# A change to a kernel

A Trainium2 kernel in raw Bass. Each change is traced through the code before it is run; then its result is given, and at the end why.

## The inputs

From the reference program:

~~~python
kernel_name = 'mk_cond_seq_d4_seqx_r4_4664d1'
~~~

The reference program's inputs, by name, type and shape:

~~~text
x: float32 [16, 256, 256]
condB_dt: float32 [16]
itok_B_0_15: int32 [16]
condB_t: float32 [16]
itok_B_34_63: int32 [16]
fside_Bx16xSxS_0: float32 [16, 16, 256, 256]
mask_Bx1xSxS_bk0: bool [16, 1, 256, 256]
L0_cond_A_grid: float32 [2, 256, 256]
L0_cond_B_grid: float32 [3, 256, 256]
L1_cond_down_W: float32 [64, 256]
L1_cond_down_b: float32 [64]
L1_cond_up_W: float32 [256, 64]
L1_cond_up_b: float32 [256]
L1_cond_expert_W: float32 [16, 64, 64]
L1_cond_expert_b: float32 [16, 64]
L1_cond_domain_emb: float32 [16, 64]
L1_cond_ln_gamma: float32 [256]
L1_cond_ln_beta: float32 [256]
L2_cond_W1: float32 [128, 512]
L2_cond_b1: float32 [512]
L2_cond_W2: float32 [512, 512]
L2_cond_b2: float32 [512]
L2_cond_Wsc: float32 [512, 256]
L2_cond_bsc: float32 [256]
L2_cond_Wsh: float32 [512, 256]
L2_cond_bsh: float32 [256]
L2_cond_gamma: float32 [256, 256]
L2_cond_beta: float32 [256, 256]
L2_cond_W_in: float32 [256, 256]
L2_cond_b_in: float32 [256]
L2_cond_W_out: float32 [256, 256]
L2_cond_b_out: float32 [256]
L3_cond_W_ada: float32 [256, 512]
L3_cond_b_ada: float32 [512]
L3_cond_Wq: float32 [256, 256]
L3_cond_bq: float32 [256]
L3_cond_Wk: float32 [256, 256]
L3_cond_bk: float32 [256]
L3_cond_Wv: float32 [256, 256]
L3_cond_bv: float32 [256]
L3_cond_Wo: float32 [256, 256]
L3_cond_bo: float32 [256]
L3_cond_W1: float32 [256, 1024]
L3_cond_b1: float32 [1024]
L3_cond_W2: float32 [1024, 256]
L3_cond_b2: float32 [256]
L3_cond_g2: float32 [256]
L3_cond_beta2: float32 [256]
~~~

## The kernel

This version passes the check below. Parts that the changes do not touch are left out, as marked.

~~~python
from contextlib import ExitStack
import numpy as np
import concourse.bass as bass
from concourse import mybir
ALU = mybir.AluOpType
ACT = mybir.ActivationFunctionType
AXX = mybir.AxisListType.X
F32 = mybir.dt.float32
BF16 = mybir.dt.bfloat16
I32 = mybir.dt.int32
U8 = mybir.dt.uint8
P = 128
B, S, D = 16, 256, 256
PAIRS = B // 2
H, DH = 16, 16
A, E = 64, 16
EROW = 32
FF = 1024
FB = FF // P
C4 = 512
NC = 8
EPS = 1e-5
NEG = -1.0e30
BIG = 3.0e38
PAIR_W = 3 * DH
BATCH = 4
TILE = 32
CH = 2
NCH = 2 * H // CH
RING = 4
HALO = 32
LEAD = 1
HEADS = 2 * H
Q_PART = [2, 1, 0, 1, 0, 0]
K_PART = [0, 1, 2, 0, 1, 0]
Q_PLACE = [2 - part for part in Q_PART]
STACK_RUNS = [(0, 3), (3, 2), (5, 1)]
STACK = len(Q_PART) * DH
MAGIC = 12582912.0
# ... lines 40 to 43 left out
LAG_T, LAG_V = 2, 3
SLOTS = HEADS
TICKS = 4
HEAD_AT = {"scores": 0, "turn_p": 0, "times_v": 0.25, "finish_ctx": 0, "bias_and_max": 0, "copy_pt": 0, "exps": 0,
           "masks": 0}
AT = {"x4": (27.75, 46.25), "ctx_spread": (19.5, 40.5), "ctx": (19.75, 36.25), "ctx_scale": (19.5, 36.25),
# ... lines 50 to 64 left out
AT_FIRST = {"s_gelu": (3.25, 3.25), "s_sin": (0.25, 0.25), "s_se": (2.75, 2.75), "s_trig": (3.5, 3.5), "s_onehot": (4, 4),
# ... lines 66 to 69 left out
            "x1": (5.75, 12), "relu": (4.25, 7), "x1_turn": (4.75, 16.5), "x1T": (5, 7.25), "res1": (5.75, 13.75),
            "down": (6.25, 16.75), "hid": (5.75, 7.5), "expert": (6.5, 17.5), "expT": (6.5, 7.75), "up": (8.5, 18),
            "xs": (6.75, 15.5), "inv0": (10.25, 16), "x2": (7.25, 15.75), "stat0": (8, 22), "avg0": (9.25, 25),
            "var0": (10.25, 24), "inv1": (10.75, 31.5), "x2_turn": (12, 25), "aff0": (11.75, 24.5),
            "x2b": (13.5, 34.5), "y0": (6.75, 30.5), "w_in": (16, 28.75), "z": (13.25, 27.5), "avg1": (17, 29.5),
            "var1": (14.75, 30), "inv2": (15.75, 35.75), "aff1": (15, 32), "y1": (8, 32), "w_out": (20.5, 34.5),
            "x3": (18.5, 35), "inv3": (20.25, 43.5), "xn3": (20.5, 37.75), "x3_turn": (22.5, 38.25), "x4T": (22, 38),
            "q": (22.5, 40), "qf": (28, 39.75), "q_split": (22.25, 40.25), "q_out": (28, 40.75), "k": (22.5, 40.75),
            "kf": (28, 40.5), "k_split": (22.25, 41), "k_out": (29, 42.75), "v": (28.5, 43.25), "V": (25.75, 44)}
AT_LAST = {"ctx_spread": (23.25, 35.25), "ctx": (20.5, 41.25), "ctx_scale": (20.5, 38.5), "wo": (22, 46),
           "x5": (22, 48.5), "inv5": (33.75, 45), "hn": (23.75, 53), "hn_turn": (24.25, 50.5), "hT": (23.5, 40),
           "x5b": (37.25, 73), "w1": ((25.75, 26, 27.5, 29.25), (51.75, 54.75, 59.5, 71.5)),
           "h1": ((24.75, 25.5, 27.25, 29), (47.5, 47.75, 54.25, 54.75)),
           "ff": ((24.25, 26.5, 29.5, 30.5), (54.5, 54.5, 58.25, 65)),
           "w2": ((31.25, 37, 47, 48.25), (67, 73.25, 75.75, 77.5)), "out": (55.25, 70), "store": (57, 68.75)}
SP_AT = {"front": (0, 7), "stacks": (1, 2, 9, 11), "mask": 6, "rows": (12, 3)}
END = 2 * SLOTS
STEPS = FB // 2
GROUP = 8
GROUPS = HEADS // GROUP
BATCHES = HEADS // BATCH
ORDER = [0, 2, 4, 6, 1, 3, 5, 7]
PR = 2
SIG = 1.702
WARM = {"begin": 50, "s_h2": 6, ("down", 0): 2, ("expert", 0): 2, ("up", 0): 2, ("avg0", 0): 4, ("w_in", 0): 10,
        ("w_out", 0): 6, ("x3_turn", 0): 14, ("q", 0): 3}
def wait_alone(eng, sem, value):
    eng.wait_ge(sem, value)
    eng.nop(nofuse=True)
def window(ap, offset, dims):
    first = list(ap.ap[0])
    return bass.AP(ap.tensor, ap.offset + offset, [first] + [list(d) for d in dims])
def adapter_to_attention_kernel(nc, i, out):
    with ExitStack() as keep:
        def sb(name, shape, dt=F32):
            return keep.enter_context(nc.sbuf_tensor(name, shape, dt))
        def sem(name):
            return keep.enter_context(nc.semaphore(name))
        ident = sb("ident", [P, P])
# ... lines 109 to 124 left out
        wq, wk, wv, wo = (sb(n, [P, 2, D]) for n in ("wq", "wk", "wv", "wo"))
# ... lines 126 to 136 left out
        rows_dram = nc.dram_tensor("rows_dram", [B, 2 * D], F32, kind="Internal").ap()
        eb = sb("eb", [P, B])
        dt_row = sb("dt_row", [P, B])
        sel_dram = nc.dram_tensor("sel_dram", [B, A, A], F32, kind="Internal").ap()
        part_dram = nc.dram_tensor("part_dram", [2, 2, 3, D, S], BF16, kind="Internal").ap()
# ... lines 142 to 158 left out
        F = sb("F", [P, 4, D])
        bufs = sb("front", [P, 2, 9, 2, D])
        p_a0, p_b0, p_b1, p_b2, p_u, p_w, X1, X3, x1 = ([bufs[:, b, n] for b in range(2)] for n in range(9))
# ... lines 162 to 184 left out
        V = sb("V", [P, 4, H // 2, PAIR_W])
# ... lines 186 to 190 left out
        PT = sb("PT", [P, BATCH, 2, S])
        rsum = sb("rsum", [P, GROUPS, 2, GROUP])
        rinv = sb("rinv", [P, GROUPS, 2, GROUP])
        tanh = sb("tanh", [P, 2 * S])
        ctxU = sb("ctxU", [P, 2, 2 * S])
        ctxT = sb("ctxT", [P, 2, 2 * S])
        spread = tanh
        rows = tanh[0:B, :]
        h2_raw = tanh[:, 0:P]
        cond_raw = tanh[:, P:3 * P]
        x5 = sb("x5", [P, 4, D])
        x5b = x5
        end_ffT = qs[:, 0:H * S].bitcast(F32).rearrange("p (f n) -> p f n", f=FB)
        etab = qs[0:EROW + 1, :].bitcast(F32)
        sel = ks[:, 0:4 * 512].bitcast(F32)
        cW1 = PT[:, 0, :, :].rearrange("p c s -> p (c s)")
        gA1, halfA = (PT[:, n, :, :] for n in (1, 2))
        cW2 = ffT[:, :, :].rearrange("p (c x) s -> p c (x s)", x=2)
        cWsc = x5
        cWsh = ctxU[:, :, :].rearrange("p c (x s) -> p (c x) s", x=2)
        cWada = ctxT
        stats = sb("stats", [P, 4, 6])
# ... lines 213 to 223 left out
        G, SP_, TP = (keep.enter_context(nc.psum_tensor(n, [P, 2, 512], F32))
                      for n in ("G", "scores_ps", "PT_ps"))
        CP, FP = (keep.enter_context(nc.psum_tensor(n, [P, 512], F32)) for n in ("ctx_ps", "ff_ps"))
        Gt = G[:, :, :].rearrange("p c (t n) -> p (c t) n", t=2)
        GF = [G[:, b, :].rearrange("p (c s) -> p c s", c=2) for b in range(2)]
        Ft = FP[:, :].rearrange("p (t n) -> p t n", t=2)
        SB, TB = ([x[:, b, :].rearrange("p (t n) -> p t n", t=2) for b in range(2)] for x in (SP_, TP))
        END_W1 = [TB[0], TB[1], SB[1], GF[0]]
        END_W2 = [GF[1][:, 0, :], SB[0][:, 1, :]]
# ... lines 233 to 260 left out
        mstat_ok, mstat_mm, mstat_read, affine_ok, y_ok, var_ok, rstd_ok, stored = (
            [sem(f"{n}{b}") for b in range(2)]
            for n in ("mstat_ok", "mstat_mm", "mstat_read", "affine_ok", "y_ok", "var_ok", "rstd_ok", "stored"))
        back_var_ok, back_rstd_ok = sem("back_var_ok"), sem("back_rstd_ok")
        part_written = [[sem(f"{n}_written{b}") for b in range(2)] for n in "qk"]
        stack_loaded = [sem(f"stack_loaded{n}") for n in range(4)]
        mask_ok, identb_ok = sem("mask_ok"), sem("identb_ok")
        score_mm, biased, prob_ok, pt_tr, pt_ok, pv_mm, ctx_ok = (
            sem(n) for n in ("score_mm", "biased", "prob_ok", "pt_tr", "pt_ok", "pv_mm", "ctx_ok"))
        ctx_tr, spread_ok, ctxT_ok, wo_mm, x5_ok, hn_ok, hn_tr, hT_ok = (
            sem(n) for n in ("ctx_tr", "spread_ok", "ctxT_ok", "wo_mm", "x5_ok", "hn_ok", "hn_tr", "hT_ok"))
        x5b_ok, w1_mm, tanh_ok, ff_ok, w2_mm, out_ok = (
            sem(n) for n in ("x5b_ok", "w1_mm", "tanh_ok", "ff_ok", "w2_mm", "out_ok"))
        done = {n: sem(f"{n}_links") for n in ("front", "back")}
        x_in = i["x"].rearrange("(i b) (c p) y -> i p (b c) y", b=2, p=P)
        x_out = out.rearrange("(i b) (c p) y -> i p (b c) y", b=2, p=P)
        mask_in = i["mask_Bx1xSxS_bk0"].rearrange("(i b) o (c p) k -> i p (b o c) k", b=2, p=P)
        side_in = i["fside_Bx16xSxS_0"].rearrange("(i b) h (c p) k -> i p (b h c) k", b=2, p=P)
        sel_in = sel_dram.rearrange("b a o -> a b o")
        sel_out = sel_dram.rearrange("b a o -> b (a o)").rearrange("b (k t x) -> t b k x", k=2, t=4)
        part_out = part_dram.rearrange("w b j (c p) n -> w b p j c n", p=P)
        part_in = part_dram.rearrange("w b j (d h) n -> w b (j d) h n", h=H)
        def mat(name):
            return i[name].rearrange("(c p) n -> p c n", p=P)
        def grid(name, m):
            return i[name][m].rearrange("(c p) y -> p c y", p=P)
        def bc(ap, n):
            return window(ap, 0, [[0, n], list(ap.ap[1])])
        block = keep.enter_context(nc.Block())
        def ends(j, b):
            return j == PAIRS - 1 and b == 1
        def bank(step, j, b, m=0):
            if not ends(j, b):
                return Ft
            return END_W1[m] if step == "w1" else {"ctx": GF[0], "wo": GF[1], "hn": SB[0]}[step]
        def k_bank(j, b):
            return Ft if j == 0 and b == 0 else GF[b]
        def ff_at(j, b):
            return end_ffT if ends(j, b) else ffT
        def tanh_at(j, b, m):
            if not ends(j, b):
                return tanh[:, :]
            return bias[:, m % RING, 0:2, :].rearrange("p q k -> p (q k)")
        def ticks(count):
            return [n / TICKS for n in range(count * TICKS)]
        def run(eng, heads, front, back):
            def head(j, n, with_back):
                for name, part in heads.items():
                    if n % 1 == HEAD_AT[name]:
                        part(j, int(n), with_back)
            def turn(j, first=False, second=False, last=False):
                for n in ticks(SLOTS):
                    head(j, n, not first)
                    if not first and not second:
                        back(j - 2, n + 2 * SLOTS)
                    if not first:
                        back(j - 1, n + SLOTS)
                    back(j, n)
                    front(j, n + SLOTS)
                    if not last:
                        front(j + 1, n)
            for n in ticks(SLOTS):
                front(0, n)
            turn(0, first=True)
            turn(1, second=True)
            for j in range(2, PAIRS - 1):
                turn(j)
            turn(PAIRS - 1, last=True)
            for n in ticks(END):
                head(PAIRS - 1, n + HEADS, True)
                back(PAIRS - 2, n + 2 * SLOTS)
                back(PAIRS - 1, n + SLOTS)
        def slot(step, j, b):
            return (AT_FIRST if j == 0 and step in AT_FIRST else AT_LAST if j == PAIRS - 1 and step in AT_LAST else AT)[step][b]
        def seqs(step, j, n):
            return [b for b in range(2) if slot(step, j, b) == n]
        def once(step, j, n):
            return j == 0 and AT_FIRST[step][0] == n
        def pieces(step, j, n):
            return [(b, m) for b in range(2) for m in range(len(slot(step, j, b))) if slot(step, j, b)[m] == n]
        def later(j):
            return j > 0
        def head_at(n):
            b, slot = divmod(n, H)
            return b, slot // GROUP * GROUP + ORDER[slot % GROUP]
        def lagged(j, n, lag, with_back):
            if n >= lag:
                return (j, n - lag) if n - lag < HEADS else None
            return (j - 1, n - lag + HEADS) if with_back else None
        class Links:
            def __init__(self, eng, name):
                self.eng, self.name, self.n = eng, name, 0
            def __call__(self, ins, alone=False):
                self.n += 1
                ins.then_inc(done[self.name], 1)
                if alone:
                    wait_alone(self.eng, done[self.name], self.n)
                else:
                    self.eng.wait_ge(done[self.name], self.n)
        @block.sync
        def _(sp):
            def load_front(j, b):
                sp.dma_start(F[:, 2 * b:2 * b + 2, :], x_in[j, :, 2 * b:2 * b + 2, :]).then_inc(f_loaded[b], 16)
            def load_rows(j, b):
                seq = 2 * j + b
                sp.dma_start(ada[:, :], rows_dram[seq:seq + 1, :].partition_broadcast(P)).then_inc(ada_loaded[b], 16)
            def load_mask(j):
                sp.dma_start(mask_raw[:, :, :], mask_in[j]).then_inc(mask_loaded, 16)
            def load_stacks(j, b, g):
                mine = slice(g * GROUP, (g + 1) * GROUP)
                for w, order in enumerate((Q_PLACE, K_PART)):
                    if g == 0:
                        wait_alone(sp, part_written[w][b], (j + 1) * 16)
                    for s, count in STACK_RUNS:
                        src = part_in[w, b, order[s] * DH:(order[s] + count) * DH, mine]
                        sp.dma_start(stacks[w][s * DH:(s + count) * DH, b, mine, :], src
                                     ).then_inc(stack_loaded[2 * b + g], 16)
            def turn(j, first, last):
                for c in range(NCH):
                    for b in range(2):
                        if c == SP_AT["front"][b] and not last:
                            wait_alone(sp, x1_pre, LEAD + 2 * j + b + 1)
                            load_front(j + 1, b)
                        for g in range(2):
                            if c == SP_AT["stacks"][2 * b + g]:
                                if not first:
                                    wait_alone(sp, score_mm, (j - 1) * HEADS + b * H + (g + 1) * GROUP)
                                load_stacks(j, b, g)
                    if c == SP_AT["rows"][1]:
# ... lines 390 to 455 left out
        def _(pool):
            def next_mask(j, b):
                pool.wait_ge(mask_loaded, (j + 1) * 16)
                if later(j):
                    pool.wait_ge(score_mm, (j - 1) * HEADS + (b + 1) * H)
                pool.nop(nofuse=True)
                half = slice(2 * b, 2 * b + 2)
                nc.gpsimd.tensor_scalar(mask_add[:, half, :], mask_raw[:, half, :], NEG, None, ALU.mult).then_inc(mask_ok, 1)
            def inv_std(v, r, v_ok, r_ok, count):
                pool.wait_ge(v_ok, count)
                nc.gpsimd.tensor_tensor(r, v, half_neg[:, 0:r.shape[1]], ALU.pow).then_inc(r_ok, 1)
            def front(j, n):
                def inv(b, m, k):
                    inv_std(var[:, b, 0:m], rstd[:, b, 0:m], var_ok[b], rstd_ok[b], 4 * j + k + 1)
                for b in seqs("prods_p", j, n):
                    pool.wait_ge(f_loaded[b], (j + 1) * 16)
                    if later(j):
                        pool.wait_ge(part_written[0][b], j * 16)
                        pool.wait_ge(part_written[1][b], j * 16)
                    else:
                        pool.wait_ge(gA0_in, 16)
                        pool.wait_ge(gB1_in, 16)
                    for dst, g in ((p_a0, gA0), (p_b1, gB1)):
                        nc.gpsimd.tensor_tensor(dst[b], F[:, 2 * b:2 * b + 2, :], g[:, :, :],
                                                ALU.mult).then_inc(prods, 1)
                if once("s_fill", j, n):
                    nc.gpsimd.memset(V[:, :, :, :], 0.0).then_inc(ones_set, 1)
                    nc.gpsimd.tensor_copy(identb[:, :], ident[:, :]).then_inc(identb_ok, 1)
                if once("s_mask", j, n):
                    next_mask(0, 0)
                    next_mask(0, 1)
                for b in seqs("res1", j, n):
                    if not later(j):
                        pool.wait_ge(adapter_loaded, 6 * 16)
                    pool.wait_ge(x1_ok, 2 * j + b + 1)
                    nc.gpsimd.tensor_tensor(res1[b], x1[b], bc(up_b[:, :], 2), ALU.add).then_inc(res1_ok, 1)
                for b in seqs("inv0", j, n):
                    inv(b, 2, 0)
                for b in seqs("inv1", j, n):
                    inv(b, 1, 1)
                for b in seqs("x2b", j, n):
                    if not later(j):
                        pool.wait_ge(film_loaded, 4 * 16)
                    pool.wait_ge(x2_ok, 2 * j + b + 1)
                    nc.gpsimd.tensor_tensor(x2b[b], x2[b], bc(b_out[:, :], 2), ALU.add).then_inc(x2b_ok, 1)
                for b in seqs("inv2", j, n):
                    inv(b, 1, 2)
                for b in seqs("inv3", j, n):
                    inv(b, 2, 3)
                for b in seqs("x4", j, n):
                    half = x4[:, 2 * b:2 * b + 2, :]
                    pool.wait_ge(ada_loaded[b], (j + 1) * 16)
                    pool.wait_ge(xn3_ok, 2 * j + b + 1)
                    if later(j):
                        pool.wait_ge(x5_ok, 2 * (j - 1) + b + 1)
                    nc.gpsimd.tensor_tensor(half, xn3[b], bc(ada[:, 0:D], 2), ALU.mult).then_inc(x4_ok, 1)
                    pool.wait_ge(x4_ok, 2 * (2 * j + b) + 1)
                    nc.gpsimd.tensor_tensor(half, half, bc(ada[:, D:2 * D], 2), ALU.add).then_inc(x4_ok, 1)
            def back(j, n):
                for b in seqs("ctx_spread", j, n):
                    pool.wait_ge(ctx_ok, LEAD + GROUPS * j + GROUPS // 2 * (b + 1))
                    if b or later(j):
                        pool.wait_ge(ff_ok, (2 * j + b) * STEPS)
                    pool.nop(nofuse=True)
                    nc.gpsimd.tensor_copy(spread[:, :], window(rinv[:, 2 * b, :, :], 0, [[1, 4 * GROUP], [0, DH]])
                                          ).then_inc(spread_ok, 1)
                for b in seqs("inv5", j, n):
                    inv_std(back_var[:, 2 * b:2 * b + 2, 0], back_rstd[:, 2 * b:2 * b + 2, 0], back_var_ok,
                            back_rstd_ok, 2 * j + b + 1)
                for b in seqs("x5b", j, n):
                    if not later(j):
                        pool.wait_ge(back_loaded, 7 * 16)
                    pool.wait_ge(hn_ok, 2 * j + b + 1)
                    half = slice(2 * b, 2 * b + 2)
                    nc.gpsimd.tensor_tensor(x5b[:, half, :], x5[:, half, :], bc(b2[:, :], 2), ALU.add).then_inc(x5b_ok, 1)
            def masks(j, n, with_back):
                last = j == PAIRS - 1
                if n == AT["mask"][0] and not last and n < SLOTS:
                    next_mask(j + 1, 0)
                if n == AT["mask"][1] and with_back:
                    next_mask(j, 1)
            nc.gpsimd.memset(ident[:, :], 0.0).then_inc(idn, 1)
            pool.wait_ge(idn, 1)
            nc.gpsimd.affine_select(out=ident[:, :], in_=ident[:, :], compare_op=ALU.not_equal, fill=1.0,
                                    base=0, pattern=[[-1, P]], channel_multiplier=1).then_inc(const_set, 1)
            nc.gpsimd.memset(mean_mat[:, :], 1.0 / P).then_inc(const_set, 1)
            nc.gpsimd.memset(half_neg[:, :], -0.5).then_inc(const_set, 1)
            nc.gpsimd.memset(zero_eps[:, 0:1], 0.0).then_inc(const_set, 1)
            nc.gpsimd.memset(zero_eps[:, 1:2], EPS).then_inc(const_set, 1)
            pool.wait_ge(const_set, 5)
            run(pool, {"masks": masks}, front, back)
        @block.vector
        def _(dve):
            link, link_b = Links(dve, "front"), Links(dve, "back")
            def row_stats(link, src, st, m, v, v_ok):
                tiles = src.shape[1]
                for t in range(tiles):
                    ins = nc.vector.bn_stats(out=st[:, t, :], in_=src[:, t, :])
                link(ins, alone=True)
                for t in range(tiles):
                    ins = nc.vector.bn_aggr(out=m[:, t, :], in_=st[:, t, :])
                link(ins)
                nc.vector.tensor_scalar(v, m[:, :, 1], EPS, None, ALU.add).then_inc(v_ok, 1)
            def row_norm(dst, src, m, r):
                for t in range(src.shape[1]):
                    ins = nc.vector.tensor_scalar(dst[:, t, :], src[:, t, :], m[:, t, 0:1], r[:, t:t + 1],
                                                  ALU.subtract, ALU.mult)
                return ins
            def whole_stats(link, b, x):
                for c in range(2):
                    ins = nc.vector.bn_stats(out=stats[:, 2 * b + c, :], in_=x[:, c, :])
                link(ins, alone=True)
                link(nc.vector.bn_aggr(out=ms[:, b, :], in_=stats[:, 2 * b:2 * b + 2, :].rearrange("p c n -> p (c n)")))
                mean, square = ms[:, b, 0:1], ms[:, b, 1:2]
                nc.vector.scalar_tensor_tensor(out=square, in0=mean, scalar=mean, in1=square,
                                               op0=ALU.mult, op1=ALU.add).then_inc(mstat_ok[b], 1)
            def whole_var(link, b, count):
                dve.wait_ge(mstat_mm[b], count)
                nc.vector.tensor_tensor(gs[:, b, :], G[:, b, 0:2], zero_eps[:, :], ALU.add).then_inc(mstat_read[b], 1)
                dve.wait_ge(mstat_read[b], count)
                link(nc.vector.tensor_tensor(nmr[:, b:b + 1], gs[:, b, 0:1], gs[:, b, 0:1], ALU.mult))
                nc.vector.tensor_tensor(var[:, b, 0:1], gs[:, b, 1:2], nmr[:, b:b + 1], ALU.subtract).then_inc(var_ok[b], 1)
            def affine(link, dst, src, b):
                link(nc.vector.scalar_tensor_tensor(out=dst, in0=src, scalar=gs[:, b, 0:1], in1=gammaT[:, :, :],
                                                    op0=ALU.subtract, op1=ALU.mult))
                nc.vector.scalar_tensor_tensor(out=dst, in0=dst, scalar=rstd[:, b, 0:1], in1=betaT[:, :, :],
                                               op0=ALU.mult, op1=ALU.add).then_inc(affine_ok[b], 1)
            inner, left, right = slice(1, D - 1), slice(0, D - 2), slice(2, D)
            def front(j, n):
# ... lines 585 to 730 left out
                for b in seqs("xn3", j, n):
                    mine = slice(2 * b, 2 * b + 2)
                    dve.wait_ge(rstd_ok[b], 4 * j + 4)
                    row_norm(xn3[b], x3[b], mv[:, mine, :], rstd[:, b, :]).then_inc(xn3_ok, 1)
                for w in range(2):
                    for b in seqs(("q_split", "k_split")[w], j, n):
# ... lines 737 to 744 left out
                for b in seqs("V", j, n):
                    dve.wait_ge(qkv_mm[2], 2 * j + b + 1)
                    if later(j):
                        dve.wait_ge(pv_mm, LEAD + (j - 1) * BATCHES + (b + 1) * BATCHES // 2)
                    else:
                        dve.wait_ge(ones_set, 1)
                        dve.wait_ge(qkv_loaded, 7 * 16)
                    for t in range(2):
                        ins = nc.vector.tensor_tensor(
                            window(V[:, :, :, :], (2 * b + t) * (H // 2) * PAIR_W, [[PAIR_W, H // 2], [2 * DH, 2], [1, DH]]),
                            GF[b][:, t, :].rearrange("p (i e d) -> p i e d", e=2, d=DH),
                            bv[:, :].rearrange("p (i e d) -> p i e d", e=2, d=DH), ALU.add)
                    ins.then_inc(V_ok, 1)
            def back(j, n):
                for b in seqs("ctx_scale", j, n):
                    mine = slice(b * S, (b + 1) * S)
                    dve.wait_ge(ctx_tr, 2 * j + b + 1)
                    nc.vector.tensor_tensor(ctxT[:, :, mine], bank("ctx", j, b), ctxU[:, :, mine], ALU.mult).then_inc(ctxT_ok, 1)
                for b in seqs("x5", j, n):
                    half = slice(2 * b, 2 * b + 2)
                    dve.wait_ge(wo_mm, LEAD + 2 * j + b + 1)
                    dve.wait_ge(x4_ok, 2 * (2 * j + b + 1))
                    if later(j):
                        dve.wait_ge(stored[b], 16 * j)
                    nc.vector.tensor_tensor(x5[:, half, :], bank("wo", j, b), x4[:, half, :], ALU.add).then_inc(x5_ok, 1)
                    dve.wait_ge(x5_ok, 2 * j + b + 1)
                    row_stats(link_b, x5[:, half, :], back_stats[:, half, :], back_mv[:, half, :],
                              back_var[:, half, 0], back_var_ok)
                for b in seqs("hn", j, n):
                    half = slice(2 * b, 2 * b + 2)
                    dve.wait_ge(back_rstd_ok, 2 * j + b + 1)
                    row_norm(ff_at(j, b)[:, 0:2, :], x5[:, half, :], back_mv[:, half, :], back_rstd[:, half, 0]).then_inc(hn_ok, 1)
                for b, m in pieces("ff", j, n):
                    dve.wait_ge(tanh_ok, (2 * j + b) * STEPS + m + 1)
                    pair = ff_at(j, b)[:, 2 * m:2 * m + 2, :].rearrange("p f n -> p (f n)")
                    nc.vector.scalar_tensor_tensor(out=pair, in0=tanh_at(j, b, m), scalar=1.0, in1=pair,
                                                   op0=ALU.add, op1=ALU.mult).then_inc(ff_ok, 1)
                for b in seqs("out", j, n):
                    dve.wait_ge(w2_mm, 2 * j + b + 1)
                    dve.wait_ge(x5b_ok, 2 * j + b + 1)
                    half = x5b[:, 2 * b:2 * b + 2, :]
                    if not ends(j, b):
                        nc.vector.tensor_tensor(half, Ft, half, ALU.add).then_inc(out_ok, 1)
                        continue
                    for t in range(2):
                        ins = nc.vector.tensor_tensor(half[:, t, :], END_W2[t], half[:, t, :], ALU.add)
                    ins.then_inc(out_ok, 1)
            def bias_and_max(j, n, with_back):
                if n >= HEADS:
                    return
                c = n // CH
                dve.wait_ge(bias_loaded[c % RING], (j * (NCH // RING) + c // RING + 1) * 16 * CH)
                dve.wait_ge(score_mm, j * HEADS + n + 1)
                dve.nop(nofuse=True)
                for q in range(2):
                    t = bias[:, c % RING, 2 * (n % CH) + q, :]
                    nc.vector.tensor_tensor_reduce(
                        out=t, in0=SP_[:, n % 2, q * S:(q + 1) * S],
                        in1=t, scale=-1.0, scalar=BIG,
                        op0=ALU.add, op1=ALU.min, accum_out=nmax[:, n, q:q + 1]).then_inc(biased, 1)
            def finish_group(j, g):
                b, half = divmod(g, 2)
                dve.wait_ge(pv_mm, LEAD + j * BATCHES + 2 * (g + 1))
                if half == 0 and later(j):
                    dve.wait_ge(spread_ok, 2 * (j - 1) + b + 1)
                nc.vector.reciprocal(rinv[:, g, :, :], rsum[:, g, :, :])
                nc.vector.tensor_copy(ctxU[:, half, b * S:(b + 1) * S], CP[:, 0:S]).then_inc(ctx_ok, 1)
            def finish_ctx(j, n, with_back):
                if n % GROUP == LAG_V and (n > LAG_V or with_back) and n <= HEADS + LAG_V:
                    if n > LAG_V:
                        finish_group(j, n // GROUP - 1)
                    else:
                        finish_group(j - 1, GROUPS - 1)
# ... lines 818 to 827 left out
        def _(act):
            def evac(dst, src, done_sem, scale=1.0, b=0.0):
                ins = nc.scalar.activation(dst, src, ACT.Identity, bias=b, scale=scale)
                if done_sem is not None:
                    ins.then_inc(done_sem, 1)
            def front(j, n):
# ... lines 834 to 850 left out
                if once("s_bq", j, n):
                    act.wait_ge(qkv_loaded, 7 * 16)
                    nc.scalar.mul(bq[:, :], bq[:, :], DH ** -0.5).then_inc(scaled, 1)
                    act.wait_ge(scaled, 1)
                if once("s_h2", j, n):
# ... lines 856 to 878 left out
                for b in seqs("hid", j, n):
                    if not later(j):
                        act.wait_ge(adapter_loaded, 6 * 16)
                    act.wait_ge(down_mm, 2 * j + b + 1)
                    nc.scalar.activation(hidT[b], GF[b][:, 0, 0:P], ACT.Gelu, bias=down_b[:, 0:1]).then_inc(hid_ok, 1)
                for b in seqs("expT", j, n):
                    if not later(j):
# ... lines 886 to 915 left out
            def back(j, n):
                for b in seqs("hT", j, n):
                    act.wait_ge(hn_tr, 2 * j + b + 1)
                    for c in range(2):
                        evac(ctxT[:, c, b * S:(b + 1) * S], bank("hn", j, b)[:, c, :], hT_ok if c else None, scale=g2[:, c:c + 1],
                             b=beta2[:, c:c + 1])
                for b, m in pieces("h1", j, n):
                    act.wait_ge(w1_mm, (2 * j + b) * STEPS + m + 1)
                    if m > 0 and not ends(j, b):
                        act.wait_ge(ff_ok, (2 * j + b) * STEPS + m)
                    for e in range(2):
                        f = 2 * m + e
                        nc.scalar.activation(tanh_at(j, b, m)[:, e * S:(e + 1) * S], bank("w1", j, b, m)[:, e, :], ACT.Tanh,
                                             bias=b1s[:, f:f + 1], scale=SIG / 2)
                    for e in range(2):
                        f = 2 * m + e
                        ins = nc.scalar.activation(ff_at(j, b)[:, f, :], bank("w1", j, b, m)[:, e, :], ACT.Identity, bias=b1[:, f:f + 1])
                    ins.then_inc(tanh_ok, 1)
                for b in seqs("store", j, n):
                    act.wait_ge(out_ok, LEAD + 2 * j + b + 1)
                    act.dma_start(x_out[j, :, 2 * b:2 * b + 2, :], x5b[:, 2 * b:2 * b + 2, :]).then_inc(stored[b], 16)
            def exps(j, n, with_back):
                if n >= HEADS:
                    return
                g, h = n // GROUP, ORDER[n % GROUP]
                if with_back or n >= PR:
                    act.wait_ge(pt_tr, LEAD + j * HEADS + n - PR + 1)
                for q in range(2):
                    act.wait_ge(biased, LEAD + j * 2 * HEADS + 2 * n + q + 1)
                    ins = nc.scalar.activation(Pr[:, n % PR, q, :], bias[:, n // CH % RING, 2 * (n % CH) + q, :],
                                               ACT.Exp, bias=nmax[:, n, q:q + 1], scale=-1.0,
                                               accum_out=rsum[:, g, q, h:h + 1])
                ins.then_inc(prob_ok, 1)
            def copy_pt(j, n, with_back):
                which = lagged(j, n, LAG_T, with_back)
                if which is None:
                    return
                j, m = which
                act.wait_ge(pt_tr, LEAD + j * HEADS + m + 1)
                if m % BATCH == 0:
                    act.wait_ge(pv_mm, LEAD + j * BATCHES + m // BATCH)
                nc.scalar.activation(PT[:, m % BATCH, :, :].rearrange("p c q -> p (c q)"),
                                     TP[:, m % 2, :], ACT.Identity).then_inc(pt_ok, 1)
# ... lines 959 to 976 left out
            act.dma_start(downT[:, :, :], mat("downT")).then_inc(adapter_loaded, 16)
            act.wait_ge(up_zero, 2)
            for t in range(2):
                act.dma_start(upT[t * A:(t + 1) * A, t, :], i["upT"]).then_inc(adapter_loaded, 16)
                act.dma_start(down_b[t * A:(t + 1) * A, :], i["L1_cond_down_b"].rearrange("(a o) -> a o", o=1)
                              ).then_inc(adapter_loaded, 16)
            act.dma_start(up_b[:, :], i["L1_cond_up_b"].partition_broadcast(P)).then_inc(adapter_loaded, 16)
            run(act, {"copy_pt": copy_pt, "exps": exps}, front, back)
            for b in range(2):
                act.wait_ge(stored[b], 16 * PAIRS)
        @block.tensor
        def _(pe):
            def turned(dst, src):
                for t in range(2):
                    for c in range(2):
                        ins = pe.transpose(dst[:, c, t * P:(t + 1) * P], src[:, t, c * P:(c + 1) * P], ident[:, :])
                return ins
            def warm(where, bank=CP):
                for _ in range(WARM.get(where, 0)):
                    pe.matmul(bank[:, 0:P], mean_mat[:, :], mean_mat[:, :], start=True, stop=True)
            def by_feature(w, xT, dst):
                for m in range(2):
                    for c in range(2):
                        ins = pe.matmul(dst[:, m, :], w[:, c, m * P:(m + 1) * P], xT[:, c, :],
                                        start=(c == 0), stop=(c == 1))
                return ins
            def by_token(w, xT, b):
                for t in range(2):
                    for c in range(2):
                        ins = pe.matmul(GF[b][:, t, :], xT[:, c, t * P:(t + 1) * P], w[:, c, :],
                                        start=(c == 0), stop=(c == 1))
                return ins
            def front(j, n):
# ... lines 1010 to 1025 left out
                if once("s_h2t", j, n):
                    pe.wait_ge(const_set, 5)
                    pe.wait_ge(h2_raw_ok, 1)
                    pe.transpose(FP[:, P:2 * P], h2_raw, ident[:, :]).then_inc(h2_tr, 1)
                if once("s_sel", j, n):
                    pe.wait_ge(a_loaded, 4 * 16)
# ... lines 1032 to 1116 left out
                for k in range(2):
                    for b in seqs(("avg0", "avg1")[k], j, n):
                        if not later(j):
                            warm((("avg0", "avg1")[k], b))
                        pe.wait_ge(mstat_ok[b], 2 * j + k + 1)
                        pe.matmul(G[:, b, 0:2], mean_mat[:, :], ms[:, b, :], start=True, stop=True).then_inc(mstat_mm[b], 1)
                    if k == 0:
                        for b in seqs("x2_turn", j, n):
                            pe.wait_ge(mstat_read[b], 2 * j + 1)
                            turned(GF[b], x2[b]).then_inc(x2_tr, 1)
                        for b in seqs("w_in", j, n):
                            if not later(j):
                                warm(("w_in", b))
                            pe.wait_ge(y_ok[b], 2 * j + 1)
                            if not later(j):
                                pe.wait_ge(film_loaded, 4 * 16)
                            by_feature(w_in, yT[b], GF[b]).then_inc(win_mm, 1)
                for b in seqs("w_out", j, n):
                    if not later(j):
# ... lines 1136 to 1139 left out
                for b in seqs("x3_turn", j, n):
                    if not later(j):
                        warm(("x3_turn", b))
                    pe.wait_ge(xn3_ok, 2 * j + b + 1)
                    turned(GF[b], xn3[b]).then_inc(x3_tr, 1)
                for b in seqs("q", j, n):
                    if not later(j):
                        warm(("q", b))
                    pe.wait_ge(x4T_ok, LEAD + 2 * j + b + 1)
                    if not later(j):
                        pe.wait_ge(qkv_loaded, 7 * 16)
                    by_feature(wq, x4T[:, :, b * S:(b + 1) * S], GF[b]).then_inc(qkv_mm[0], 1)
                for b in seqs("k", j, n):
                    if not later(j):
# ... lines 1154 to 1160 left out
                    pe.wait_ge(qk_ok[0], 2 * j + b + 1)
                    if k_bank(j, b) is not Ft:
                        pe.wait_ge(qk_ok[1], 2 * j + b + 1)
                    by_token(wv, x4T[:, :, b * S:(b + 1) * S], b).then_inc(qkv_mm[2], 1)
            def back(j, n):
                for b in seqs("ctx", j, n):
                    if not ends(j, b):
                        pe.wait_ge(out_ok, LEAD + 2 * j + b)
                    pe.wait_ge(spread_ok, 2 * j + b + 1)
                    for t in range(2):
                        for c in range(2):
                            ins = pe.transpose(bank("ctx", j, b)[:, c, t * P:(t + 1) * P],
                                               spread[:, (2 * c + t) * P:(2 * c + t + 1) * P], ident[:, :])
                    ins.then_inc(ctx_tr, 1)
                for b in seqs("wo", j, n):
                    pe.wait_ge(ctxT_ok, 2 * j + b + 1)
                    if not later(j):
                        pe.wait_ge(back_loaded, 7 * 16)
                    for t in range(2 * b, 2 * b + 2):
                        for c in range(2):
                            ins = pe.matmul(bank("wo", j, b)[:, t % 2, :], ctxT[:, c, t * P:(t + 1) * P], wo[:, c, :],
                                            start=(c == 0), stop=(c == 1))
                    ins.then_inc(wo_mm, 1)
                for b in seqs("hn_turn", j, n):
                    pe.wait_ge(hn_ok, 2 * j + b + 1)
                    turned(bank("hn", j, b), ff_at(j, b)[:, 0:2, :]).then_inc(hn_tr, 1)
                for b, m in pieces("w1", j, n):
                    if m == 0:
                        pe.wait_ge(hT_ok, 2 * j + b + 1)
                    elif not ends(j, b):
                        pe.wait_ge(tanh_ok, (2 * j + b) * STEPS + m)
                    for e in range(2):
                        f = 2 * m + e
                        for c in range(2):
                            ins = pe.matmul(bank("w1", j, b, m)[:, e, :], w1[:, c, f * P:(f + 1) * P], ctxT[:, c, b * S:(b + 1) * S],
                                            start=(c == 0), stop=(c == 1))
                    ins.then_inc(w1_mm, 1)
                for b, piece in pieces("w2", j, n):
                    if ends(j, b):
                        pe.wait_ge(ff_ok, (2 * j + b) * STEPS + piece + 1)
                        for f in (2 * piece, 2 * piece + 1):
                            for t in range(2):
                                ins = pe.matmul(END_W2[t], end_ffT[:, f, t * P:(t + 1) * P], w2[:, f, :],
                                                start=(f == 0), stop=(f == FB - 1))
                        if piece == STEPS - 1:
                            ins.then_inc(w2_mm, 1)
                        continue
                    t, part = divmod(piece, 2)
                    if piece == 0:
                        pe.wait_ge(ff_ok, (2 * j + b + 1) * STEPS)
                        if not later(j):
                            pe.wait_ge(scaled, 3)
                    for f in range(part * FB // 2, (part + 1) * FB // 2):
                        ins = pe.matmul(Ft[:, t, :], ffT[:, f, t * P:(t + 1) * P], w2[:, f, :],
                                        start=(f == 0), stop=(f == FB - 1))
                    if piece == 3:
                        ins.then_inc(w2_mm, 1)
            def scores(j, h, with_back):
                if j == 0 and h == 0:
# ... lines 1220 to 1225 left out
                if h % GROUP == 0:
                    pe.wait_ge(stack_loaded[h // GROUP], (j + 1) * 16 * 2 * len(STACK_RUNS))
                b, hh = head_at(h)
                pe.wait_ge(biased, LEAD + j * 2 * HEADS + 2 * max(h - 1, 0))
                pe.matmul(SP_[:, h % 2, :], identb[:, :], mask_add[:, 2 * b:2 * b + 2, :].rearrange("p q k -> p (q k)"),
                          start=True, stop=False)
# ... lines 1232 to 1236 left out
            def turn_p(j, n, with_back):
                which = lagged(j, n, LAG_T, with_back)
                if which is None:
                    return
                j, m = which
                pe.wait_ge(prob_ok, LEAD + j * HEADS + m + 1)
                pe.wait_ge(pt_ok, LEAD + j * HEADS + max(m - 1, 0))
                for q in range(2):
                    for c in range(2):
                        ins = pe.transpose(TP[:, m % 2, c * S + q * P:c * S + (q + 1) * P],
                                           Pr[:, m % PR, q, c * P:(c + 1) * P], ident[:, :])
                ins.then_inc(pt_tr, 1)
            def times_v(j, n, with_back):
# ... lines 1250 to 1258 left out
                if not odd:
                    pe.wait_ge(ctx_ok, LEAD + j * GROUPS + 2 * b + half)
                if part == 0:
                    pe.wait_ge(V_ok, 2 * j + b + 1)
                pe.wait_ge(pt_ok, LEAD + j * HEADS + m + 1)
                for c in range(2):
                    for n in range(BATCH):
# ... lines 1266 to 1274 left out
_DIRECT = ['x', 'condB_dt', 'itok_B_0_15', 'condB_t', 'itok_B_34_63', 'fside_Bx16xSxS_0', 'mask_Bx1xSxS_bk0',
# ... lines 1276 to 1281 left out
_COLUMNS = ['L2_cond_b1', 'L2_cond_b2', 'L2_cond_bsc', 'L2_cond_bsh', 'L3_cond_b_ada', 'L2_cond_b_in', 'L3_cond_bq',
            'L3_cond_bk', 'L3_cond_g2', 'L3_cond_beta2', 'L3_cond_b1']
def _shape_constants():
# ... lines 1285 to 1291 left out
    def freqs(half):
        step = np.float32(-np.log(10000.0) / (half - 1))
        return np.exp(np.arange(half, dtype=np.float32) * step).astype(np.float32)
    cols[:, 0] = np.tile(freqs(P // 2), 2)
# ... lines 1296 to 1303 left out
def kernel(**inputs):
# ... lines 1305 to 1322 left out
    for name, a in data.items():
        arrays[f"in_{name}_dram"] = a
        aps[name] = nc.dram_tensor(f"in_{name}_dram", a.shape, _mybir.dt.from_np(a.dtype), kind="ExternalInput").ap()
    out = nc.dram_tensor("out_0_dram", (B, S, D), _mybir.dt.float32, kind="ExternalOutput").ap()
# ... lines 1327 to 1330 left out
~~~

## The check

Each version is built for the chip and then run in the instruction-level simulator with its race detector on. The run must end, and the outputs must be finite and agree with the reference within bounds. A version can fail by a data race, a semaphore race, a deadlock, NaN or inf, wrong values, a read of memory that it has not written, or a refusal by the build. The simulator fills memory that was never written with NaN and refuses most reads of bytes that still belong to an earlier tile. The race detector takes semaphore waits and drains, with what follows from them, as order. Queue order serves between TensorE's matmuls and transposes, except in the row-tile case below; on another engine it does not order a compute instruction's write after an earlier compute instruction's read, whatever the distance. It also counts as data races, when nothing orders them, two engines on one PSUM bank and 32-partition quadrant, reads included; two matmuls from different row tiles of one tiling mode into one bank and quadrant; and two Pool instructions in which different Q7 cores both read or both write the same 16 partitions, the cores being counted from each operand's start partition. A wait on an engine's compute instruction covers its earlier compute instructions. Most reads of SBUF or PSUM bytes last written under another tensor's name are refused, padding included.

## Change 1, to the kernel above

~~~diff
--- before.py
+++ after.py
@@ -76,13 +76,14 @@
             "x3": (18.5, 35), "inv3": (20.25, 43.5), "xn3": (20.5, 37.75), "x3_turn": (22.5, 38.25), "x4T": (22, 38),
             "q": (22.5, 40), "qf": (28, 39.75), "q_split": (22.25, 40.25), "q_out": (28, 40.75), "k": (22.5, 40.75),
             "kf": (28, 40.5), "k_split": (22.25, 41), "k_out": (29, 42.75), "v": (28.5, 43.25), "V": (25.75, 44)}
-AT_LAST = {"ctx_spread": (23.25, 35.25), "ctx": (20.5, 41.25), "ctx_scale": (20.5, 38.5), "wo": (22, 46),
+AT_LAST = {"ctx_spread": (23.25, 28.5), "ctx": (20.5, 30.75), "ctx_scale": (20.5, 30.75), "wo": (22, 33.75),
            "x5": (22, 48.5), "inv5": (33.75, 45), "hn": (23.75, 53), "hn_turn": (24.25, 50.5), "hT": (23.5, 40),
            "x5b": (37.25, 73), "w1": ((25.75, 26, 27.5, 29.25), (51.75, 54.75, 59.5, 71.5)),
            "h1": ((24.75, 25.5, 27.25, 29), (47.5, 47.75, 54.25, 54.75)),
            "ff": ((24.25, 26.5, 29.5, 30.5), (54.5, 54.5, 58.25, 65)),
            "w2": ((31.25, 37, 47, 48.25), (67, 73.25, 75.75, 77.5)), "out": (55.25, 70), "store": (57, 68.75)}
 SP_AT = {"front": (0, 7), "stacks": (1, 2, 9, 11), "mask": 6, "rows": (12, 3)}
+AT_END = {"rinv": 33, "spread": 34, "ctx": 33.5, "factor": 34, "wo": 35}
 END = 2 * SLOTS
 STEPS = FB // 2
 GROUP = 8
@@ -200,6 +201,8 @@
         cond_raw = tanh[:, P:3 * P]
         x5 = sb("x5", [P, 4, D])
         x5b = x5
+        end_spread = p_a0[1][:, :, :].rearrange("p c n -> p (c n)")
+        end_factor = p_b0[1][:, 0, :]
         end_ffT = qs[:, 0:H * S].bitcast(F32).rearrange("p (f n) -> p f n", f=FB)
         etab = qs[0:EROW + 1, :].bitcast(F32)
         sel = ks[:, 0:4 * 512].bitcast(F32)
@@ -271,6 +274,7 @@
             sem(n) for n in ("ctx_tr", "spread_ok", "ctxT_ok", "wo_mm", "x5_ok", "hn_ok", "hn_tr", "hT_ok"))
         x5b_ok, w1_mm, tanh_ok, ff_ok, w2_mm, out_ok = (
             sem(n) for n in ("x5b_ok", "w1_mm", "tanh_ok", "ff_ok", "w2_mm", "out_ok"))
+        end_rinv_ok, end_factor_ok = sem("end_rinv_ok"), sem("end_factor_ok")
         done = {n: sem(f"{n}_links") for n in ("front", "back")}
         x_in = i["x"].rearrange("(i b) (c p) y -> i p (b c) y", b=2, p=P)
         x_out = out.rearrange("(i b) (c p) y -> i p (b c) y", b=2, p=P)
@@ -338,6 +342,8 @@
             return j == 0 and AT_FIRST[step][0] == n
         def pieces(step, j, n):
             return [(b, m) for b in range(2) for m in range(len(slot(step, j, b))) if slot(step, j, b)[m] == n]
+        def at_end(step, j, n):
+            return j == PAIRS - 1 and AT_END[step] == n
         def later(j):
             return j > 0
         def head_at(n):
@@ -513,11 +519,21 @@
                     nc.gpsimd.tensor_tensor(half, half, bc(ada[:, D:2 * D], 2), ALU.add).then_inc(x4_ok, 1)
             def back(j, n):
                 for b in seqs("ctx_spread", j, n):
+                    if ends(j, b):
+                        pool.wait_ge(ctx_ok, LEAD + GROUPS * j + 3)
+                        pool.nop(nofuse=True)
+                        nc.gpsimd.tensor_copy(end_spread[:, 0:S], window(rinv[:, 2, :, :], 0, [[1, 2 * GROUP], [0, DH]])
+                                              ).then_inc(spread_ok, 1)
+                        continue
                     pool.wait_ge(ctx_ok, LEAD + GROUPS * j + GROUPS // 2 * (b + 1))
                     if b or later(j):
                         pool.wait_ge(ff_ok, (2 * j + b) * STEPS)
                     pool.nop(nofuse=True)
                     nc.gpsimd.tensor_copy(spread[:, :], window(rinv[:, 2 * b, :, :], 0, [[1, 4 * GROUP], [0, DH]])
+                                          ).then_inc(spread_ok, 1)
+                if at_end("spread", j, n):
+                    pool.wait_ge(end_rinv_ok, 1)
+                    nc.gpsimd.tensor_copy(end_spread[:, S:2 * S], window(rinv[:, 3, :, :], 0, [[1, 2 * GROUP], [0, DH]])
                                           ).then_inc(spread_ok, 1)
                 for b in seqs("inv5", j, n):
                     inv_std(back_var[:, 2 * b:2 * b + 2, 0], back_rstd[:, 2 * b:2 * b + 2, 0], back_var_ok,
@@ -759,7 +775,17 @@
                 for b in seqs("ctx_scale", j, n):
                     mine = slice(b * S, (b + 1) * S)
                     dve.wait_ge(ctx_tr, 2 * j + b + 1)
+                    if ends(j, b):
+                        nc.vector.tensor_tensor(ctxT[:, 0, mine], bank("ctx", j, b)[:, 0, :], ctxU[:, 0, mine], ALU.mult
+                                                ).then_inc(ctxT_ok, 1)
+                        continue
                     nc.vector.tensor_tensor(ctxT[:, :, mine], bank("ctx", j, b), ctxU[:, :, mine], ALU.mult).then_inc(ctxT_ok, 1)
+                if at_end("rinv", j, n):
+                    dve.wait_ge(prob_ok, LEAD + PAIRS * HEADS)
+                    nc.vector.reciprocal(rinv[:, 3, :, :], rsum[:, 3, :, :]).then_inc(end_rinv_ok, 1)
+                if at_end("factor", j, n):
+                    dve.wait_ge(ctx_tr, 2 * PAIRS + 1)
+                    nc.vector.tensor_copy(end_factor, GF[0][:, 1, :]).then_inc(end_factor_ok, 1)
                 for b in seqs("x5", j, n):
                     half = slice(2 * b, 2 * b + 2)
                     dve.wait_ge(wo_mm, LEAD + 2 * j + b + 1)
@@ -786,9 +812,9 @@
                     if not ends(j, b):
                         nc.vector.tensor_tensor(half, Ft, half, ALU.add).then_inc(out_ok, 1)
                         continue
-                    for t in range(2):
-                        ins = nc.vector.tensor_tensor(half[:, t, :], END_W2[t], half[:, t, :], ALU.add)
-                    ins.then_inc(out_ok, 1)
+                    nc.vector.tensor_tensor(half[:, 0, :], END_W2[0], half[:, 0, :], ALU.add).then_inc(out_ok, 1)
+                    dve.wait_ge(w2_mm, 2 * PAIRS + 1)
+                    nc.vector.tensor_tensor(half[:, 1, :], END_W2[1], half[:, 1, :], ALU.add).then_inc(out_ok, 1)
             def bias_and_max(j, n, with_back):
                 if n >= HEADS:
                     return
@@ -805,6 +831,10 @@
             def finish_group(j, g):
                 b, half = divmod(g, 2)
                 dve.wait_ge(pv_mm, LEAD + j * BATCHES + 2 * (g + 1))
+                if j == PAIRS - 1 and g == GROUPS - 1:
+                    dve.wait_ge(end_factor_ok, 1)
+                    nc.vector.tensor_tensor(ctxT[:, 1, S:2 * S], CP[:, 0:S], end_factor, ALU.mult).then_inc(ctxT_ok, 1)
+                    return
                 if half == 0 and later(j):
                     dve.wait_ge(spread_ok, 2 * (j - 1) + b + 1)
                 nc.vector.reciprocal(rinv[:, g, :, :], rsum[:, g, :, :])
@@ -933,6 +963,11 @@
                     ins.then_inc(tanh_ok, 1)
                 for b in seqs("store", j, n):
                     act.wait_ge(out_ok, LEAD + 2 * j + b + 1)
+                    if ends(j, b):
+                        act.dma_start(x_out[j, :, 2:3, :], x5b[:, 2:3, :]).then_inc(stored[b], 16)
+                        act.wait_ge(out_ok, LEAD + 2 * PAIRS + 1)
+                        act.dma_start(x_out[j, :, 3:4, :], x5b[:, 3:4, :]).then_inc(stored[b], 16)
+                        continue
                     act.dma_start(x_out[j, :, 2 * b:2 * b + 2, :], x5b[:, 2 * b:2 * b + 2, :]).then_inc(stored[b], 16)
             def exps(j, n, with_back):
                 if n >= HEADS:
@@ -983,7 +1018,7 @@
             act.dma_start(up_b[:, :], i["L1_cond_up_b"].partition_broadcast(P)).then_inc(adapter_loaded, 16)
             run(act, {"copy_pt": copy_pt, "exps": exps}, front, back)
             for b in range(2):
-                act.wait_ge(stored[b], 16 * PAIRS)
+                act.wait_ge(stored[b], 16 * (PAIRS + b))
         @block.tensor
         def _(pe):
             def turned(dst, src):
@@ -1167,13 +1202,35 @@
                     if not ends(j, b):
                         pe.wait_ge(out_ok, LEAD + 2 * j + b)
                     pe.wait_ge(spread_ok, 2 * j + b + 1)
+                    if ends(j, b):
+                        for t in range(2):
+                            ins = pe.transpose(GF[0][:, 0, t * P:(t + 1) * P], end_spread[:, t * P:(t + 1) * P], ident[:, :])
+                        ins.then_inc(ctx_tr, 1)
+                        continue
                     for t in range(2):
                         for c in range(2):
                             ins = pe.transpose(bank("ctx", j, b)[:, c, t * P:(t + 1) * P],
                                                spread[:, (2 * c + t) * P:(2 * c + t + 1) * P], ident[:, :])
                     ins.then_inc(ctx_tr, 1)
+                if at_end("ctx", j, n):
+                    pe.wait_ge(ctxT_ok, 2 * PAIRS)
+                    pe.wait_ge(spread_ok, 2 * PAIRS + 1)
+                    for t in range(2):
+                        ins = pe.transpose(GF[0][:, 1, t * P:(t + 1) * P], end_spread[:, S + t * P:S + (t + 1) * P], ident[:, :])
+                    ins.then_inc(ctx_tr, 1)
+                if at_end("wo", j, n):
+                    pe.wait_ge(ctxT_ok, 2 * PAIRS + 1)
+                    for t in range(2):
+                        ins = pe.matmul(GF[1][:, t, :], ctxT[:, 1, S + t * P:S + (t + 1) * P], wo[:, 1, :],
+                                        start=False, stop=(t == 1))
+                    ins.then_inc(wo_mm, 1)
                 for b in seqs("wo", j, n):
                     pe.wait_ge(ctxT_ok, 2 * j + b + 1)
+                    if ends(j, b):
+                        for t in range(2):
+                            pe.matmul(GF[1][:, t, :], ctxT[:, 0, S + t * P:S + (t + 1) * P], wo[:, 0, :],
+                                      start=(t == 0), stop=False)
+                        continue
                     if not later(j):
                         pe.wait_ge(back_loaded, 7 * 16)
                     for t in range(2 * b, 2 * b + 2):
@@ -1198,12 +1255,12 @@
                 for b, piece in pieces("w2", j, n):
                     if ends(j, b):
                         pe.wait_ge(ff_ok, (2 * j + b) * STEPS + piece + 1)
-                        for f in (2 * piece, 2 * piece + 1):
-                            for t in range(2):
+                        for t in range(2):
+                            for f in (2 * piece, 2 * piece + 1):
                                 ins = pe.matmul(END_W2[t], end_ffT[:, f, t * P:(t + 1) * P], w2[:, f, :],
                                                 start=(f == 0), stop=(f == FB - 1))
-                        if piece == STEPS - 1:
-                            ins.then_inc(w2_mm, 1)
+                            if piece == STEPS - 1:
+                                ins.then_inc(w2_mm, 1)
                         continue
                     t, part = divmod(piece, 2)
                     if piece == 0:
~~~

### Trace

1. Hunks in order.
- AT_LAST moves the b=1 entries: ctx_spread 28.5, ctx and ctx_scale 30.75, wo 33.75. AT_END is new.
- `end_spread` views `p_a0[1]` and `end_factor` views `p_b0[1][:, 0, :]`, both in tensor `front`.
- New semaphores `end_rinv_ok` and `end_factor_ok`, and a helper `at_end`.
- Pool: the (7,1) spread is split into two copies, for rinv group 2 and group 3.
- DVE: ctx_scale does c=0 only; new steps `rinv` and `factor`; `out` is split by t; finish_group(7,3) multiplies CP straight into ctxT.
- ACT: the last store becomes two DMAs; the final wait is 16*(PAIRS+b).
- PE: (7,1) ctx and wo are split across GF[0] and GF[1]; w2 is ordered t-outer with two increments.

2. Are the steps emitted exactly once? `back(7, n)` runs with n in 0..31.75 in turn(7), and again as `back(PAIRS - 1, n + SLOTS)` for 32..95.75. So 28.5 and 30.75 fall in turn(7), and 33, 33.5, 33.75, 34 and 35 in the end loop. All are quarter ticks. Heads precede back within a tick.

3. Spread part one. Pool waits ctx_ok 1+28+3 = 32. `finish_ctx` at n=27 calls group 27//8-1 = 2, whose ctx_ok increment is the 31st after LEAD, giving 32. rinv[:,2] is written just before it on DVE. The copy takes 16 scalars repeated 16 times = 256 columns, equal to S. Formerly columns (2c+t)*P held group c, q=t; for c=0 that is t*P, which the new PE slices match. The c=1 half sits at S+t*P. The mapping holds.

4. Who else uses p_a0[1]? Pool's `prods_p` waits part_written before writing it, so q/k parts sent to DRAM may live there, and the aliases are in lines left out. Could the part DMA for (7,1) still be reading? SP does `wait_alone(sp, part_written[w][b], (j + 1) * 16)` for both w before loading stacks. PE waits `stack_loaded[2]` at head 16, pv_mm follows, DVE's group 2 waits pv_mm, and Pool waits ctx_ok 32. The part DMAs are therefore before the write. Front products for b=1 are consumed upstream of those parts. `end_factor` is written after ctx_tr 17, further down the same chain. Both bytes keep the tensor name `front`.

5. Removed wait: Pool's `ff_ok` 60 for b=1. It guarded `spread` = tanh against (7,0); the new copy does not touch tanh. Did it also guard ctxT's b=1 columns? Their previous readers are w1 of (6,1), and DVE itself waited tanh_ok for that sequence's ff, which follows w1_mm. The b=0 spread still waits ff_ok 56, and spread_ok 16 comes after it. Closed.

6. GF[0] at 30.75. Previous reader for b=0 is `V`; times_v has `pe.wait_ge(V_ok, 2 * j + b + 1)` when part == 0, so PE already holds V_ok 15, and 16 for GF[1] once b=1 heads began. Transposes write column block 0, ctx_tr becomes 16, DVE reads block 0 and ctxT_ok becomes 16. PE then waits `ctxT_ok` 16 before writing block 1, so DVE and PE do not meet in that bank. DVE's factor read follows ctx_tr 17. The later w1 piece 3 in GF[0] comes after PE's ctxT_ok 17 wait, which follows the factor read.

7. The reciprocal of group 3 at 33. `prob_ok` 1+256 = 257 is ACT's exps for head 31; the increment is on q=1 and covers q=0. Old reader of rinv[:,3] is Pool's spread for (6,1), spread_ok 14; DVE waited 2*6+1+1 = 14 in finish_group(7,2). Pool's second copy waits end_rinv_ok 1 and makes spread_ok 17, exactly PE's 2*PAIRS+1.

8. Deadlock? PE 33.5 needs Pool 34, which follows inv5 b=0 (DVE x5 at 22) and needs DVE 33, which needs ACT exps 31, which needs pt_tr for m=29 (PE n=31) and biased (DVE n=31). PE's w2 at 31.25 needs ff_ok 60, from DVE at 30.5. DVE 30.75 needs PE 30.75, which needs Pool 28.5, which needs DVE 27. DVE 34 needs PE 33.5. DVE 35 needs pv_mm 1+56+8 = 65, from PE's final times_v at about 34.25 (body partly left out); before it PE's wo at 33.75 needs only ctxT_ok 16. PE 35 needs ctxT_ok 17 from DVE 35. Does the last times_v need the dropped ctx_ok increment? The last `ctx_ok` wait in times_v is for 1+28+2+1 = 32, which exists; value 33 is awaited by no printed line. No cycle.

9. Accumulation in GF[1]. At 33.75, t=0 has start=True, t=1 start=False. The Trainium skill's PSUM page says `first_mm` clears the whole 2 KiB bank's bits in the written quadrants, so t=1 finds clear bits and overwrites. Both c=1 matmuls at 35 find set bits and add. Between them PE emits turn_p and times_v into TP and CP, not GF[1]. Would the t=0 group lacking a stop matter? The same page measures `last_mm` as having no effect. A start on t=1 would have been harmless at that moment too; the chosen flags give the right sum.

10. finish_group(7,3): one PSUM input CP, one SBUF input end_factor, same start partition, output in ctxT[:,1,256:512]. `end_factor_ok` orders the same-engine read after the copy. ctxU's role for c=1 is replaced by the direct product, the same value. wo_mm gets its increment only at 35, so it reaches 17 for x5's wait 1+14+1+1.

11. w2 and out. At piece 3, t=0's last matmul raises w2_mm to 16 and t=1's to 17. DVE reads GF[1] after 16 while PE may still write SB[0]: different banks. The second add waits 17. Each t has its own bank, so start at f=0 cannot clear the other. GF[1]'s wo data were read by x5 long before, ahead of the ff_ok wait.

12. out_ok: first add gives 1+15+1 = 17, second 18 = LEAD+2*PAIRS+1. ACT stores row block 2 after 17 and block 3 after 18; the second DVE write touches block 3 only. stored[1] ends at 7*16+32 = 144 = 16*9; stored[0] at 128. Two DMAs share the semaphore, but only the full total is awaited, so partial counts cannot mislead.

13. Capacity: no new SBUF or PSUM tensors; two semaphores more, whose total is not countable from the printed lines.

14. Weighing: no step leaves a fault. The riskiest new access is Pool's write into `p_a0[1]`, whose aliases are unseen; SP's `part_written` wait through stack_loaded, pv_mm and ctx_ok 32 closes it. Next is the split accumulation in GF[1], closed by the bank-wide clear. The forecast is a pass.

Verdict before the run: it passes the check (chance of passing: 83 in 100).

### Result

The version deadlocked.

~~~text
DeadlockException: Deadlock detected!
simulate(): machine quiescent with 24 timeline(s) still parked — deadlock:
  core 0 I-13405: parked on SemWait { wait: SyncWait { sync_type: semaphore, id: 228, ant_name: Some("hn_ok"), wait_mode: sem_ge_imm, wait_value: Some(15), wait_reg: None }, receive_overhead_ns: 29 }
  core 0 I-13623: parked on SemWait { wait: SyncWait { sync_type: semaphore, id: 97, ant_name: Some("barrier_Pool_Activation_PE_DVE_SP_release"), wait_mode: sem_ge_imm, wait_value: Some(1), wait_reg: None }, receive_overhead_ns: 0 }
  core 0 I-1594: parked on SemWait { wait: SyncWait { sync_type: semaphore, id: 222, ant_name: Some("ctx_ok"), wait_mode: sem_ge_imm, wait_value: Some(32), wait_reg: None }, receive_overhead_ns: 8 }
  core 0 I-5364: parked on SemWait { wait: SyncWait { sync_type: semaphore, id: 205, ant_name: Some("back_rstd_ok"), wait_mode: sem_ge_imm, wait_value: Some(15), wait_reg: None }, receive_overhead_ns: 7 }
[cut]
~~~

## Trying a fix

The message, cut after four entries, shows waits for `ctx_ok` 32, `back_rstd_ok` 15 and `hn_ok` 15. The first is Pool's new `ctx_spread` for (7,1), at tick 28.5. DVE's `hn` for (7,0), at 23.75, needs 2*7+0+1 = 15 from Pool's `inv5`, placed at 33.75 and thus behind that spread. But `ctx_ok` 32 comes from `finish_group(7, 2)` at DVE tick 27, behind `hn`: a cycle. PE's `hn_turn` waits for `hn_ok` behind it. Moving the b=1 `ctx_spread` entry from 35.25 to 28.5 set it off. A repair can put `inv5` b=0 ahead of the spread on Pool. Placing the spread at 34 does so and moves no other Pool step ahead of its passing position; at 34 it still precedes the `at_end` spread.

~~~diff
--- before.py
+++ after.py
@@ -77,5 +77,5 @@
             "q": (22.5, 40), "qf": (28, 39.75), "q_split": (22.25, 40.25), "q_out": (28, 40.75), "k": (22.5, 40.75),
             "kf": (28, 40.5), "k_split": (22.25, 41), "k_out": (29, 42.75), "v": (28.5, 43.25), "V": (25.75, 44)}
-AT_LAST = {"ctx_spread": (23.25, 28.5), "ctx": (20.5, 30.75), "ctx_scale": (20.5, 30.75), "wo": (22, 33.75),
+AT_LAST = {"ctx_spread": (23.25, 34), "ctx": (20.5, 30.75), "ctx_scale": (20.5, 30.75), "wo": (22, 33.75),
            "x5": (22, 48.5), "inv5": (33.75, 45), "hn": (23.75, 53), "hn_turn": (24.25, 50.5), "hT": (23.5, 40),
            "x5b": (37.25, 73), "w1": ((25.75, 26, 27.5, 29.25), (51.75, 54.75, 59.5, 71.5)),
~~~

Pool now runs `inv5` for (7,0), whose input DVE makes at 22, before it waits for `ctx_ok` 32. DVE can pass `hn` and reach 27, so both Pool copies follow, the second after DVE's reciprocal at 33. PE at 30.75 and 33.5 gets `spread_ok` 16 and 17. No count or space changes. The remaining risk is a second fault hidden behind the deadlock, in the unseen users of `p_a0[1]` and `p_b0[1]` or in the split accumulation; a pass is more likely. Chance of passing: 85 in 100.

The patched version passed the check.

The run confirms that the order of Pool's steps was the fault and that the later steps of the split also pass; the patched version was not run on a chip. The patch cures it. It gives up the early place of the b=1 spread, which now stands behind `inv5` on Pool, and keeps the rest of the change. Moving `inv5` for b=0 to 28.25 would also put it ahead of the spread at 28.5; that was not run, and the `AT` entries of the (6, b) steps that share those ticks are partly left out.

## Why change 1 failed

The rule comes from the code: each engine takes its instructions in the order in which they are emitted, so a later instruction cannot supply a count on which an earlier wait of the same engine depends. Before the change the spread at 35.25 lay after `inv5` at 33.75, which kept this order. A chip would hang too, since its engines also meet only through semaphores.

The trace in hindsight. Step 8 went wrong. It says "DVE 30.75 needs PE 30.75, which needs Pool 28.5, which needs DVE 27", then ends "No cycle." It followed the awaited count to its producer, but never asked which waits stand before DVE 27 on DVE. The step even names `inv5` b=0, yet uses it only as something Pool 34 follows, tied to x5 at 22.

`AT_LAST` prints all three deciding numbers: 28.5, `"inv5": (33.75, 45)` and `"hn": (23.75, 53)`.

Step 3 has the right value 32 and producer n=27, but never placed them against Pool's other steps. Step 14's forecast rested on step 8, so it falls with it. Step 9 has a harmless slip: `turn_p` last emits at n=33 (33 - `LAG_T` = 31), before PE's `wo` at 33.75, so of the two heads it names only `times_v` falls between the `wo` halves. Its remark that a start on t=1 would have been harmless is false: both t blocks lie in one bank, so that start would clear the bits of t=0, and the c=1 matmul at 35 would then overwrite the t=0 partial sum instead of adding to it.

To carry over. When a step with a wait is moved earlier in an engine's tick table, list that engine's steps it now precedes and check that the awaited increment, with every wait before it on its own engine, depends on none of them.
